# A change to a kernel

A Trainium2 kernel in Tile. Each change is traced through the code before it is run; then its result is given, and at the end why.

## The inputs

The reference program's inputs, by name, type and shape:

~~~text
L0_attn_u: float32 [4, 2048, 512]
L0_attn_W_omega: float32 [64, 512]
L0_attn_b_omega: float32 [64]
L0_attn_W_zeta: float32 [64, 512]
L0_attn_b_zeta: float32 [64]
L0_attn_W_B: float32 [128, 512]
L0_attn_b_B: float32 [128]
L0_attn_C: float32 [512, 128]
L0_attn_D_mat: float32 [512, 512]
L0_ffn_W_r: float32 [512, 512]
L0_ffn_W_k: float32 [512, 512]
L0_ffn_W_v: float32 [512, 512]
L0_ffn_mu_r: float32 [512]
L0_ffn_mu_k: float32 [512]
L0_c: float32 [4, 512]
L0_wmod: float32 [512, 3072]
~~~

## The kernel

This version passes the check below.

~~~python
from contextlib import ExitStack
import concourse.bass as bass
import concourse.tile as tile
from concourse import mybir
from concourse.bass import ts
from concourse.masks import make_identity
from concourse._compat import with_exitstack
F32 = mybir.dt.float32
AF = mybir.ActivationFunctionType
ALU = mybir.AluOpType
PSUM = bass.MemoryType.PSUM
DRAM = bass.MemoryType.DRAM
DT = 0.01
OMEGA_MIN = 0.0001
OMEGA_MAX = 100.0
GATE_MIN = 0.25
EPS = 1e-5
P = 128
B, T, D, M = 4, 2048, 512, 64
KC = D // P
W = 256
NT = W // P
Q = B // 2
L = 8
NB = T // W
NCH = W // L
QC = Q * NCH
SA, CM, CA, SB, CB = range(5)
class Unit:
    def __init__(self, i):
        self.s, self.b = divmod(i, B)
        self.t0 = self.s * W
        self.tag = f"{self.s}_{self.b}"
@with_exitstack
def adaln_layer_kernel(ctx: ExitStack, tc: tile.TileContext, x, x_t, c_t, wmod, w_gate, w_b, b_gate, b_f, c_mat, d_mat,
                       d_t, w_r, w_k, w_v, mu_r, mu_k, out):
    nc = tc.nc
    const = ctx.enter_context(tc.tile_pool(name="const", bufs=1))
    dram = ctx.enter_context(tc.tile_pool(name="dram", bufs=1, space=DRAM))
    ident = const.tile([P, P], F32, name="ident")
    make_identity(nc, ident)
    ctx.enter_context(tc.manual_schedule())
    ones = const.tile([P, P], F32, name="ones")
    neg_half = const.tile([P, NT], F32, name="neg_half")
    start = const.tile([P, 2, Q], F32, name="start")
    mod = const.tile([P, 5, KC, B], F32, name="mod")
    gb = const.tile([P, KC, B], F32, name="gb")
    d0 = const.tile([P, B, D], F32, name="d0")
    cg = const.tile([P, B, D], F32, name="cg")
    dg = const.tile([P, B, KC, D], F32, name="dg")
    wgb = const.tile([P, B, KC, 4 * M], F32, name="wgb")
    wvb = const.tile([P, B, KC, D], F32, name="wvb")
    bias = const.tile([P, 2, B], F32, name="bias")
    rs = const.tile([P, B, T // P], F32, name="rs")
    now_f = const.tile([P, B, 2, KC], F32, name="now_f")
    prev_f = const.tile([P, B, 2, KC], F32, name="prev_f")
    first_f = const.tile([P, B, 2, KC], F32, name="first_f")
    carry = const.tile([P, B, KC], F32, name="carry")
    wr = const.tile([P, KC, D], F32, name="wr")
    wk = const.tile([P, KC, D], F32, name="wk")
    bcol = const.tile([P, 2], F32, name="bcol")
    mus = const.tile([P, 2, KC], F32, name="mus")
    omus = const.tile([P, 2, KC], F32, name="omus")
    musm = const.tile([P, 2, KC], F32, name="musm")
    ga = const.tile([P, KC, B], F32, name="ga")
    off = const.tile([P, KC, B], F32, name="off")
    d0c = const.tile([P, KC, B], F32, name="d0c")
    spare = const.tile([P, 1], F32, name="spare")
    ct = const.tile([P, KC, B], F32, name="ct")
    sig = const.tile([P, KC, B], F32, name="sig")
    st = const.tile([P, KC, B], F32, name="st")
    p1 = ctx.enter_context(tc.tile_pool(name="p1", bufs=1))
    p2 = ctx.enter_context(tc.tile_pool(name="p2", bufs=2))
    p3 = ctx.enter_context(tc.tile_pool(name="p3", bufs=3))
    ps1 = ctx.enter_context(tc.tile_pool(name="ps1", bufs=1, space=PSUM))
    ps2 = ctx.enter_context(tc.tile_pool(name="ps2", bufs=2, space=PSUM))
    ps3 = ctx.enter_context(tc.tile_pool(name="ps3", bufs=3, space=PSUM))
    def room_transposed(u):
        return p3.tile([P, KC, W], F32, tag="xt", name=f"xt_{u.tag}")
    def load_transposed(u, t, queue=nc.sync):
        for n in range(NT):
            queue.dma_start(t[:, :, ts(n, P)], x_t[u.b, u.t0 // P + n])
    def load_natural(u, t, queue=nc.sync):
        queue.dma_start(t, x[u.b, u.t0 : u.t0 + W, :].rearrange("(n p) d -> p n d", p=P))
    def tile_stats(src, mv, name):
        stats = p2.tile([P, 6], F32, tag="stats", name=f"stats_{name}")
        nc.vector.bn_stats(stats, src)
        nc.vector.bn_aggr(mv, stats)
    y_of = {}
    class Part:
        def __init__(self, s, q0, nq, pre, f):
            self.s, self.q0, self.nq, self.qc = s, q0, nq, nq * NCH
            self.pre, self.f = (
                t.rearrange("p (j l q c) -> p j l q c", j=2, l=L, q=nq) for t in (pre, f)
            )
            self.tag = f"{s}_{q0}"
    parts_of = {}
    def part(s, q):
        if s not in parts_of:
            pre, f = (
                p2.tile([P, 2 * L * QC], F32, tag=tag, name=f"{tag}_{s}") for tag in ("pre", "f")
            )
            if s == 0:
                n = 2 * L * NCH
                parts_of[s] = [Part(s, h, 1, pre[:, ts(h, n)], f[:, ts(h, n)]) for h in range(Q)]
            else:
                parts_of[s] = [Part(s, 0, Q, pre, f)] * Q
        return parts_of[s][q]
    class Gates:
        def __init__(self, unit):
            self.u = unit
            self.r = rs[:, unit.b, unit.t0 // P : unit.t0 // P + NT]
        def load(self):
            self.xs = []
            for n in range(NT):
                t = p3.tile([P, D], F32, tag="xs", name=f"xs_{self.u.tag}_{n}")
                nc.sync.dma_start(t, x[self.u.b, self.u.t0 + n * P : self.u.t0 + (n + 1) * P, :])
                self.xs.append(t)
        def norm_dve(self):
            tag = self.u.tag
            mv = p2.tile([P, NT, 2], F32, tag="mv", name=f"mv_a{tag}")
            for n in range(NT):
                tile_stats(self.xs[n], mv[:, n, :], f"a{tag}_{n}")
            var = p2.tile([P, NT], F32, tag="var", name=f"var_{tag}")
            nc.vector.tensor_scalar_add(var, mv[:, :, 1], EPS)
            nc.gpsimd.tensor_tensor(self.r, var, neg_half, ALU.pow)
        def norm(self, junk=False):
            tag = self.u.tag
            mean = p2.tile([P, NT], F32, tag="nmean", name=f"nmean_{tag}")
            var = p2.tile([P, NT], F32, tag="var", name=f"var_{tag}")
            to = self.xs
            if junk:
                t = p1.tile([P, 2, W], F32, tag="g", name=f"junk_{tag}")
                to = [t.rearrange("p i w -> p (i w)")] * NT
            for n, (t, src) in enumerate(zip(to, self.xs)):
                nc.scalar.activation(t, src, AF.Identity, scale=-1.0 / D, accum_out=mean[:, n : n + 1])
            for n, (t, src) in enumerate(zip(to, self.xs)):
                nc.scalar.activation(
                    t, src if junk else t, AF.Square, scale=1.0 if junk else -float(D), bias=mean[:, n : n + 1],
                    accum_out=var[:, n : n + 1],
                )
            nc.gpsimd.tensor_scalar(var, var, 1.0 / D, EPS, ALU.mult, ALU.add)
            nc.gpsimd.tensor_tensor(self.r, var, neg_half, ALU.pow)
        def send(self, queue=nc.sync):
            self.row = dram.tile([W], F32, tag=f"st{self.u.tag}", name=f"st_{self.u.tag}")
            queue.dma_start(self.row.rearrange("(n p) -> p n", p=P), self.r)
        def load_t(self):
            self.xt = room_transposed(self.u)
            load_transposed(self.u, self.xt)
        def spread(self, queue=nc.sync):
            self.bc = p2.tile([P, W], F32, tag="bc", name=f"bc_{self.u.tag}")
            queue.dma_start(self.bc, self.row.unsqueeze(0).broadcast_to([P, W]))
        def diagonal(self, room):
            self.diag = room
            for n in range(NT):
                nc.vector.tensor_scalar_mul(self.diag[:, ts(n, P)], ident, self.r[:, n : n + 1])
        def spread_now(self):
            self.bc = p2.tile([P, W], F32, tag="bc", name=f"bc_{self.u.tag}")
            pb = ps3.tile([P, W], F32, tag="px", name=f"pb_{self.u.tag}")
            for n in range(NT):
                nc.tensor.matmul(pb[:, ts(n, P)], ones, self.diag[:, ts(n, P)], start=True, stop=True)
            nc.scalar.copy(self.bc, pb)
        def project(self):
            u = self.u
            b = u.b
            self.pg = ps1.tile([P, 2, W], F32, tag="pg", name=f"pg_{u.tag}")
            for i in range(2):
                for k in range(KC):
                    nc.tensor.matmul(
                        self.pg[:, i, :], wgb[:, b, k, ts(i, P)], self.xt[:, k, :], start=(k == 0), stop=(k == KC - 1)
                    )
        def multiply(self):
            self.g = p1.tile([P, 2, W], F32, tag="g", name=f"g_{self.u.tag}")
            nc.vector.tensor_mul(self.g, self.pg, self.bc.unsqueeze(1).broadcast_to([P, 2, W]))
        def deliver(self, share=False):
            u, g = self.u, self.g
            s, b = u.s, u.b
            q, hs = b // 2, slice((b % 2) * M, (b % 2) * M + M)
            to = part(s, q)
            for i, dst in enumerate((to.pre, to.f)):
                for j in range(2):
                    src = slice(j * M, j * M + M)
                    there = dst[hs, j, :, q - to.q0, :].rearrange("p l c -> p c l")
                    here = g[src, i, :].rearrange("p (c l) -> p c l", l=L)
                    if share and i == 1:
                        nc.vector.tensor_scalar_add(there, here, bias[src, i, b : b + 1])
                    else:
                        nc.scalar.activation(there, here, AF.Identity, bias=bias[src, i, b : b + 1])
    def scan(s, q=0):
        to = part(s, q)
        pre, f, nq, qc = to.pre, to.f, to.nq, to.qc
        n_soft = nq * W
        env = {}
        def place(pool, tag, name, n, width):
            return pool.tile([P, width], F32, tag=tag, name=f"{name}_{to.tag}")[:, :n]
        def soften_act():
            o, z = (pre[:, j].rearrange("p l q c -> p (l q c)") for j in range(2))
            t = env["t"] = place(p1, "soft", "soft", n_soft, Q * W)
            nc.scalar.activation(t, o, AF.Abs)
            nc.scalar.activation(t, t, AF.Exp, scale=-1.0)
            nc.scalar.activation(z, z, AF.Exp)
            nc.scalar.activation(t, t, AF.Ln, bias=1.0)
        def soften(lo, hi):
            t = env["t"][:, lo:hi]
            o, z = (pre[:, j].rearrange("p l q c -> p (l q c)")[:, lo:hi] for j in range(2))
            nc.vector.scalar_tensor_tensor(o, o, 0.0, t, ALU.max, ALU.add)
            nc.vector.tensor_scalar(o, o, OMEGA_MIN, OMEGA_MAX, ALU.max, ALU.min)
            nc.vector.scalar_tensor_tensor(o, o, DT, o, ALU.mult, ALU.mult)
            nc.vector.tensor_scalar(t, o, DT, 1.0, ALU.mult, ALU.add)
            nc.vector.scalar_tensor_tensor(z, z, 1.0, t, ALU.add, ALU.mult)
            nc.vector.reciprocal(z, z)
        def at(kind, l):
            return pre[:, kind, l].rearrange("p q c -> p (q c)")
        def both(l):
            return f[:, :, l].rearrange("p i q c -> p i (q c)")
        cols = []
        def chunk_step(l):
            new = place(p2, "new", f"new{l}", 6 * qc, 6 * QC).rearrange("p (i j n) -> p i j n", i=2, j=3)
            gl, al = at(0, l), at(1, l)
            if l == 0:
                nc.scalar.copy(new[:, 0, 0], al)
                nc.scalar.copy(new[:, 1, 1], al)
                nc.scalar.copy(new[:, :, 2], both(0))
                nc.vector.tensor_scalar_mul(new[:, 1, 0], al, DT)
                nc.vector.scalar_tensor_tensor(new[:, 0, 1], al, -1.0, gl, ALU.mult, ALU.mult)
                cols.append(new)
                return
            prev = cols[-1]
            uv = place(p1, "uv", f"uv{l}", 6 * qc, 6 * QC).rearrange("p (i j n) -> p i j n", i=2, j=3)
            gv = place(p1, "gv", f"gv{l}", 3 * qc, 3 * QC).rearrange("p (j n) -> p j n", j=3)
            nc.vector.tensor_mul(
                uv.rearrange("p i j n -> p (i j) n"),
                prev.rearrange("p i j n -> p (i j) n"),
                al.unsqueeze(1).broadcast_to([P, 6, qc]),
            )
            nc.vector.tensor_mul(gv, uv[:, 1], gl.unsqueeze(1).broadcast_to([P, 3, qc]))
            nc.vector.scalar_tensor_tensor(new[:, 1], uv[:, 0], DT, uv[:, 1], ALU.mult, ALU.add)
            nc.vector.tensor_sub(new[:, 0], uv[:, 0], gv)
            nc.vector.tensor_add(new[:, :, 2, :], new[:, :, 2, :], both(l))
            cols.append(new)
        levels = []
        def join(v):
            if v == 0:
                levels.append(cols[-1])
            low = levels[-1].rearrange("p i j (n two) -> p i j n two", two=2)
            n = qc >> (v + 1)
            early, late = low[:, :, :, :, 0], low[:, :, :, :, 1]
            up, tmp = (
                place(p1, tag, f"{tag}_{v}", 6 * n, width).rearrange("p (i j n) -> p i j n", i=2, j=3)
                for tag, width in ((f"up{v}", 6 * (QC >> (v + 1))), ("uptmp", 3 * QC))
            )
            for i, dst in enumerate((up, tmp)):
                nc.vector.tensor_mul(
                    dst,
                    early[:, i].unsqueeze(1).broadcast_to([P, 2, 3, n]),
                    late[:, :, i, :].unsqueeze(2).broadcast_to([P, 2, 3, n]),
                )
            nc.vector.tensor_add(
                up.rearrange("p i j n -> p (i j) n"),
                up.rearrange("p i j n -> p (i j) n"),
                tmp.rearrange("p i j n -> p (i j) n"),
            )
            nc.vector.tensor_add(up[:, :, 2, :], up[:, :, 2, :], late[:, :, 2, :])
            levels.append(up)
        def apply(dst, m, state, n):
            pr = place(p1, "pr", f"pr{len(levels)}", 4 * n, 2 * QC).rearrange("p (i j n) -> p i j n", i=2, j=2)
            nc.vector.tensor_mul(pr, m[:, :, 0:2], state.unsqueeze(1).broadcast_to([P, 2, 2, n]))
            nc.vector.tensor_add(pr[:, :, 0, :], pr[:, :, 0, :], pr[:, :, 1, :])
            nc.vector.tensor_add(dst, pr[:, :, 0, :], m[:, :, 2])
        def fall_start():
            sts = env["sts"] = place(p1, "sts", "sts", 2 * qc, 2 * QC).rearrange("p (i n) -> p i n", i=2)
            sc = sts.rearrange("p i (q c) -> p i q c", q=nq)
            state = start[:, :, to.q0 : to.q0 + nq]
            nc.vector.tensor_copy(sc[:, :, :, 0], state)
            apply(state, levels.pop(), sc[:, :, :, 0], nq)
        def fall():
            m = levels.pop().rearrange("p i j (n two) -> p i j n two", two=2)[:, :, :, :, 0]
            n = qc >> (len(levels) + 1)
            step = qc // n
            by = env["sts"].rearrange("p i (n r) -> p i n r", r=step)
            apply(by[:, :, :, step // 2], m, by[:, :, :, 0], n)
        def state_step(l):
            prev = env["sts"] if l == 0 else both(l - 1)
            now = both(l)
            uv, uf = (
                place(p1, tag, f"{tag}_{l}", 2 * qc, 2 * QC).rearrange("p (i n) -> p i n", i=2) for tag in ("uv2", "uf2")
            )
            gv = place(p1, "gv2", f"gv2_{l}", qc, QC)
            nc.vector.tensor_mul(uv, prev, at(1, l).unsqueeze(1).broadcast_to([P, 2, qc]))
            nc.vector.tensor_mul(gv, uv[:, 1], at(0, l))
            nc.vector.tensor_add(uf, uv, now)
            nc.vector.tensor_sub(now[:, 0], uf[:, 0], gv)
            nc.vector.scalar_tensor_tensor(now[:, 1], uv[:, 0], DT, uf[:, 1], ALU.mult, ALU.add)
        def by_batch():
            if s not in y_of:
                y_of[s] = p2.tile([P, B, W], F32, tag="y", name=f"y_{s}")
            for q in range(nq):
                for i in range(2):
                    t = pre[:, i].rearrange("p l q c -> p (l q c)")[:, ts(q, W)]
                    nc.scalar.copy(t.rearrange("p (c l) -> p l c", l=L), f[:, i, :, q, :])
                    for r in range(2):
                        nc.sync.dma_start(y_of[s][ts(i, M), 2 * (to.q0 + q) + r, :], t[ts(r, M), :])
        depth = NCH.bit_length() - 1
        part_cost = 1.0 if nq == Q else 0.58
        steps = (
            [(lambda h=h: soften(h * W, (h + 1) * W), 3.5) for h in range(nq)]
            + [(lambda l=l: chunk_step(l), (1.8 if l else 0.7) * part_cost) for l in range(L)]
            + [(lambda v=v: join(v), 1.0 * part_cost) for v in range(depth)]
            + [(fall_start, 0.8 * part_cost)]
            + [(fall, 0.6 * part_cost) for v in range(depth)]
            + [(lambda l=l: state_step(l), 1.25 * part_cost) for l in range(L)]
        )
        return [(soften_act, 0), None] + steps + [None, (by_batch, 0)]
    class Finish:
        def __init__(self, unit):
            self.u, self.tag = unit, f"c{unit.tag}"
        def room(self):
            self.x = p3.tile([P, NT, D], F32, tag="x", name=f"x_{self.u.tag}")
        def load(self):
            u = self.u
            if not hasattr(self, "x"):
                self.room()
                load_natural(u, self.x)
            if not hasattr(self, "h"):
                self.h = room_transposed(u)
                load_transposed(u, self.h)
        def shift(self):
            xt = self.x
            nc.gpsimd.tensor_tensor(xt, xt, d0[:, self.u.b, :].unsqueeze(1).broadcast_to([P, NT, D]), ALU.add)
        def direct(self, n):
            u = self.u
            pd = ps3.tile([P, D], F32, tag="px", name=f"pd_{self.tag}_{n}")
            for k in range(KC):
                nc.tensor.matmul(pd, self.h[:, k, ts(n, P)], dg[:, u.b, k, :], start=(k == 0), stop=(k == KC - 1))
            return pd
        def add_direct(self, n, pd):
            u, xt = self.u, self.x[:, n, :]
            r = rs[:, u.b, u.t0 // P + n : u.t0 // P + n + 1]
            nc.vector.scalar_tensor_tensor(xt, pd, r, xt, ALU.mult, ALU.add)
        def products(self):
            self.pd = [self.direct(n) for n in range(NT)]
        def add_products(self):
            for n in range(NT):
                self.add_direct(n, self.pd[n])
        pd = None
        row = None
        def states(self, n):
            u = self.u
            pc = ps3.tile([P, D], F32, tag="px", name=f"pc_{self.tag}_{n}")
            if self.row is not None:
                pick = ident[:B, u.b : u.b + 1].broadcast_to([B, P])
                nc.tensor.matmul(pc, pick, self.row, start=True, stop=False)
            nc.tensor.matmul(pc, y_of[u.s][:, u.b, ts(n, P)], cg[:, u.b, :], start=(self.row is None), stop=True)
            return pc
        def attend(self, between):
            xt = self.x
            mv = p2.tile([P, NT, 2], F32, tag="mv", name=f"mv_{self.tag}")
            for n in range(NT):
                pd = self.direct(n) if self.pd is None else None
                pc = self.states(n)
                if pd is not None:
                    self.add_direct(n, pd)
                nc.vector.tensor_add(xt[:, n, :], xt[:, n, :], pc)
                tile_stats(xt[:, n, :], mv[:, n, :], f"{self.tag}_{n}")
                if n == 0:
                    between()
            rstd = p2.tile([P, NT], F32, tag="rstd", name=f"rstd_{self.tag}")
            nmr = p2.tile([P, NT], F32, tag="nmr", name=f"nmr_{self.tag}")
            nc.vector.tensor_scalar_add(rstd, mv[:, :, 1], EPS)
            nc.vector.tensor_scalar_mul(nmr, mv[:, :, 0], -1.0)
            nc.gpsimd.tensor_tensor(rstd, rstd, neg_half, ALU.pow)
            nc.gpsimd.tensor_tensor(nmr, nmr, rstd, ALU.mult)
            self.xn = p1.tile([P, NT, D], F32, tag="xn", name=f"xn_{self.tag}")
            for n in range(NT):
                nc.scalar.activation(
                    self.xn[:, n, :], xt[:, n, :], AF.Identity, bias=nmr[:, n : n + 1], scale=rstd[:, n : n + 1]
                )
        def mix(self, between):
            xn, b = self.xn, self.u.b
            mixed = self.mixed = p1.tile([P, 2, KC, W], F32, tag="mixed", name=f"mixed_{self.tag}")
            edge = p2.tile([P, 2, KC], F32, tag="edge", name=f"edge_{self.tag}")
            if self.u.s == 0:
                nc.gpsimd.tensor_copy(edge, first_f[:, b])
            else:
                nc.gpsimd.tensor_tensor(
                    edge, prev_f[:, b], carry[:, b, :].unsqueeze(1).broadcast_to([P, 2, KC]), ALU.mult
                )
            pts = []
            for g in range(KC // 2):
                pt = ps2.tile([P, 2, W], F32, tag="pt", name=f"pt_{self.tag}_{g}")
                for j in range(2):
                    for n in range(NT):
                        nc.tensor.transpose(pt[:, j, ts(n, P)], xn[:, n, ts(2 * g + j, P)], ident)
                pts.append(pt)
            for i in (1, 0):
                for k in (0, 2, 1, 3):
                    pt, m = pts[k // 2][:, k % 2, :], mixed[:, i, k, :]
                    nc.scalar.activation(
                        m, pt, AF.Identity, bias=mod[:, SB, k, b : b + 1], scale=now_f[:, b, i, k : k + 1]
                    )
                    nc.vector.scalar_tensor_tensor(
                        m[:, 1:], pt[:, : W - 1], prev_f[:, b, i, k : k + 1], m[:, 1:], ALU.mult, ALU.add
                    )
                nc.gpsimd.tensor_tensor(mixed[:, i, :, 0], mixed[:, i, :, 0], edge[:, i, :], ALU.add)
                if i == 1:
                    between()
            for g, pt in enumerate(pts):
                nc.vector.tensor_copy(carry[:, b, 2 * g : 2 * g + 2], pt[:, :, W - 1])
        def key(self):
            mixed = self.mixed
            act = self.act = p1.tile([P, KC, W], F32, tag="act", name=f"act_{self.tag}")
            for e in range(KC // 2):
                pk = ps2.tile([P, 2, W], F32, tag="pm", name=f"pk_{self.tag}_{e}")
                for j in range(2):
                    for k in range(KC):
                        nc.tensor.matmul(
                            pk[:, j, :], wk[:, k, ts(2 * e + j, P)], mixed[:, 1, k, :],
                            start=(k == 0), stop=(k == KC - 1),
                        )
                a = act[:, 2 * e : 2 * e + 2, :]
                nc.scalar.activation(a, pk, AF.Relu)
                nc.scalar.activation(a, a, AF.Square)
        def receptance(self):
            mixed = self.mixed
            self.r = []
            for n in range(NT):
                pr = ps2.tile([P, D], F32, tag="pm", name=f"pr_{self.tag}_{n}")
                for k in range(KC):
                    nc.tensor.matmul(pr, mixed[:, 0, k, ts(n, P)], wr[:, k, :], start=(k == 0), stop=(k == KC - 1))
                r = p2.tile([P, D], F32, tag="r", name=f"r_{self.tag}_{n}")
                nc.scalar.activation(r, pr, AF.Sigmoid)
                self.r.append(r)
        def value(self, between):
            act, xt, u = self.act, self.x, self.u
            for n in range(NT):
                pv = ps2.tile([P, D], F32, tag="pm", name=f"pv_{self.tag}_{n}")
                for k in range(KC):
                    nc.tensor.matmul(pv, act[:, k, ts(n, P)], wvb[:, u.b, k, :], start=(k == 0), stop=(k == KC - 1))
                r = self.r[n]
                nc.vector.tensor_mul(r, pv, r)
                nc.vector.tensor_add(r, r, xt[:, n, :])
                nc.sync.dma_start(out[u.b, u.t0 + n * P : u.t0 + (n + 1) * P, :], r)
                if n == 0:
                    between()
    fin = [Finish(Unit(i)) for i in range(NB * B)]
    gts = [Gates(Unit(i)) for i in range(NB * B)]
    def wmod_to(dst, j, pieces=1):
        n = KC // pieces
        for h in range(pieces):
            nc.sync.dma_start(
                dst[:, h * n : (h + 1) * n, :],
                wmod[h * n * P : (h + 1) * n * P, ts(j, D)].rearrange("(k p) n -> p k n", p=P),
            )
        return dst
    def weights_to(dst, src, queue):
        queue.dma_start(dst, src.rearrange("(k p) n -> p k n", p=P))
    side = []
    def take(budget):
        if side and side[0] is None:
            side.pop(0)
        while side and side[0] is not None and budget > 0:
            f, cost = side.pop(0)
            f()
            budget -= cost
    for f in fin[:3]:
        f.room()
    for i in (0, 2, 1):
        gts[i].xt = room_transposed(gts[i].u)
    fin[0].h, fin[1].h = gts[0].xt, gts[1].xt
    for i in range(3):
        gts[i].xs = [fin[i].x[:, n, :] for n in range(NT)]
    def load_both(i):
        load_natural(gts[i].u, fin[i].x)
        load_transposed(gts[i].u, gts[i].xt)
    wraw = p1.tile([P, KC, 2, 2 * M], F32, tag="xn", name="wraw")
    mixed_room = p1.tile([P, 2, KC, W], F32, tag="mixed", name="dt_room")
    dt = mixed_room.rearrange("p i k w -> p (i k w)").rearrange("p (k n) -> p k n", k=KC)
    dn, wn = wr, wvb[:, 3]
    room = p2.tile([P, B, W], F32, tag="y", name="room").rearrange("p b w -> p (b w)")
    cn = room[:, :D].rearrange("p (k n) -> p k n", k=KC)
    d0row = room[:B, D:]
    nc.sync.dma_start(ct, c_t.rearrange("(k p) b -> p k b", p=P))
    wm_ca = wmod_to(wvb[:, 0], 1, pieces=4)
    for i, src in enumerate((w_gate, w_b)):
        weights_to(wraw[:, :, i, :], src, nc.scalar)
    nc.scalar.dma_start(bcol[:, 0], b_gate.rearrange("j m -> (j m)"))
    nc.scalar.dma_start(bcol[:, 1], b_f.rearrange("j m -> (j m)"))
    for i, mu in enumerate((mu_r, mu_k)):
        nc.scalar.dma_start(mus[:, i, :], mu.rearrange("(k p) -> p k", p=P))
    nc.vector.memset(ones, 1.0)
    nc.vector.memset(neg_half, -0.5)
    nc.vector.memset(start, 0.0)
    nc.scalar.activation(sig, ct, AF.Sigmoid)
    nc.vector.tensor_mul(st, ct, sig)
    load_both(0)
    wm_sa = wmod_to(wvb[:, 1], 0)
    load_both(1)
    wm_ga = wmod_to(wvb[:, 2], 2)
    def mod_cols(wm, name):
        pt = ps2.tile([P, KC, B], F32, tag="pt", name=name)
        for e in range(KC):
            for k in range(KC):
                nc.tensor.matmul(pt[:, e, :], wm[:, k, ts(e, P)], st[:, k, :], start=(k == 0), stop=(k == KC - 1))
        return pt
    def gate_cols(dst, pt, name):
        sgn = const.tile([P, KC, B], F32, name=f"sgn{name}")
        nc.vector.tensor_scalar(sgn, pt, 0.0, 2.0, ALU.is_ge, ALU.mult)
        nc.vector.tensor_scalar_sub(sgn, sgn, 1.0)
        nc.vector.tensor_mul(dst, pt, sgn)
        nc.vector.tensor_scalar_max(dst, dst, GATE_MIN)
        nc.vector.tensor_mul(dst, dst, sgn)
    def shared_products(b):
        pw = ps2.tile([P, 4 * M], F32, tag="pm", name=f"pw{b}")
        for k in range(KC):
            nc.tensor.matmul(
                pw, mod[:, CM, k, b : b + 1].broadcast_to([P, P]), wraw[:, k].rearrange("p i n -> p (i n)"),
                start=(k == 0), stop=(k == KC - 1),
            )
        return pw
    def shared_weights(b, pw):
        for k in range(KC):
            nc.vector.scalar_tensor_tensor(
                wgb[:, b, k, :], wraw[:, k].rearrange("p i n -> p (i n)"), mod[:, CA, k, b : b + 1], pw,
                ALU.mult, ALU.subtract,
            )
    def pick(dst, row, b):
        nc.tensor.matmul(dst, ident[:B, b : b + 1].broadcast_to([B, P]), row, start=True, stop=True)
    def d_scaled(b):
        pc = ps3.tile([P, D], F32, tag="px", name=f"pca{b}")
        pick(pc, carow[:B, :], b)
        nc.vector.tensor_mul(dg[:, b], dn, pc.unsqueeze(1).broadcast_to([P, KC, D]))
    class Turn:
        def __init__(self, dst, src, scale, b, shift=None, name=""):
            self.dst, self.src, self.scale, self.b, self.shift, self.name = dst, src, scale, b, shift, name
        def rows(self):
            for e in range(KC):
                a, b = self.dst[:, e, :], self.b
                if self.shift is None:
                    nc.scalar.mul(a, self.src[:, e, :], self.scale[:, e, b : b + 1])
                else:
                    nc.scalar.activation(
                        a, self.src[:, e, :], AF.Identity, scale=self.scale[:, e, b : b + 1],
                        bias=self.shift[:, e, b : b + 1],
                    )
        def turn(self):
            self.pts = [
                ps2.tile([P, D], F32, tag="pt" if k < 2 else "pm", name=f"turn_{self.name}{self.b}_{k}")
                for k in range(KC)
            ]
            for k, pt in enumerate(self.pts):
                for e in range(KC):
                    nc.tensor.transpose(pt[:, ts(e, P)], self.dst[:, e, ts(k, P)], ident)
        def keep(self):
            for k, pt in enumerate(self.pts):
                nc.scalar.copy(self.dst[:, k, :], pt)
    class TurnC:
        def __init__(self, b):
            self.b = b
            self.nat = cg[:, b, :].rearrange("p (k n) -> p k n", k=KC)
        def rows(self):
            for e in range(KC):
                nc.scalar.mul(self.nat[:, e, :], cn[:, e, :], ga[:, e, self.b : self.b + 1])
        def turn(self):
            self.pt = ps2.tile([P, D], F32, tag="pt", name=f"turn_c{self.b}")
            for e in range(KC):
                nc.tensor.transpose(self.pt[:, ts(e, P)], self.nat[:, e, :], ident)
        def keep(self):
            nc.scalar.copy(cg[:, self.b, :], self.pt)
    def shift_factors():
        nc.gpsimd.tensor_scalar(omus, mus, -1.0, 1.0, ALU.mult, ALU.add)
        nc.gpsimd.tensor_scalar(musm, mus, 1.0, 0.0, ALU.subtract, ALU.add)
        for b in range(B):
            scale = mod[:, CB, :, b].unsqueeze(1).broadcast_to([P, 2, KC])
            shift = mod[:, SB, :, b].unsqueeze(1).broadcast_to([P, 2, KC])
            nc.gpsimd.tensor_tensor(now_f[:, b], mus, scale, ALU.mult)
            nc.gpsimd.tensor_tensor(prev_f[:, b], omus, scale, ALU.mult)
            nc.gpsimd.tensor_tensor(first_f[:, b], musm, shift, ALU.mult)
    def shift_rows():
        for b in range(B):
            pr = ps3.tile([P, D], F32, tag="px", name=f"pd0_{b}")
            pick(pr, d0row, b)
            nc.scalar.copy(d0[:, b, :], pr)
    pr = ps2.tile([P, D], F32, tag="pm", name="pca_rows")
    for k in range(KC):
        nc.tensor.matmul(pr[:B, :], st[:, k, :], wm_ca[:, k, :], start=(k == 0), stop=(k == KC - 1))
    carow = p2.tile([P, D], F32, tag="r", name="carow")
    nc.scalar.activation(carow[:B, :], pr[:B, :], AF.Identity, bias=1.0)
    nc.scalar.activation(spare, neg_half[:, :1], AF.Exp)
    weights_to(dn, d_mat, nc.scalar)
    weights_to(dt, d_t, nc.scalar)
    weights_to(cn, c_mat, nc.scalar)
    weights_to(wn, w_v, nc.scalar)
    pt = ps2.tile([P, KC, B], F32, tag="pt", name="pca_cols")
    for k in range(KC):
        nc.tensor.transpose(pt[:, k, :], carow[:B, ts(k, P)], ident[:B, :B])
    nc.vector.tensor_copy(mod[:, CA], pt)
    nc.vector.tensor_scalar_mul(mod[:, CM], mod[:, CA], 1.0 / D)
    gts[0].norm_dve()
    for b in range(2):
        shared_weights(b, shared_products(b))
    gts[0].diagonal(cg[:, 0, :W])
    gts[0].spread_now()
    nc.vector.tensor_copy(mod[:, SA], mod_cols(wm_sa, "psa"))
    load_natural(gts[2].u, fin[2].x)
    load_transposed(gts[2].u, gts[2].xt)
    gts[3].load()
    gts[3].xt = p1.tile([P, KC, W], F32, tag="act", name="xt_3")
    load_transposed(gts[3].u, gts[3].xt)
    wm_cb = wmod_to(wvb[:, 0], 4)
    pb = ps2.tile([P, 2, B], F32, tag="pt", name="pbias")
    for i in range(2):
        for k in range(KC):
            nc.tensor.matmul(pb[:, i, :], wraw[:, k, i, :], mod[:, SA, k, :], start=(k == 0), stop=(k == KC - 1))
    gts[1].norm_dve()
    nc.vector.tensor_add(bias, pb, bcol.unsqueeze(2).broadcast_to([P, 2, B]))
    gts[1].diagonal(cg[:, 1, :W])
    gts[0].project()
    gts[0].multiply()
    gts[0].deliver(share=True)
    gts[1].spread_now()
    gts[1].project()
    wm_sb = wmod_to(wvb[:, 1], 3)
    weights_to(wk, w_k, nc.sync)
    gts[1].multiply()
    gts[1].deliver(share=True)
    side += scan(0, 0)
    take(0.1)
    d_scaled(0)
    d_scaled(1)
    take(3.4)
    pmean = ps3.tile([P, KC, 2, B], F32, tag="px", name="pmean")
    for e in range(KC):
        for k in range(KC):
            nc.tensor.matmul(
                pmean[:, e], dt[:, k, ts(e, P)], mod[:, SA : CM + 1, k, :], start=(k == 0), stop=(k == KC - 1)
            )
    pt = mod_cols(wm_ga, "pga")
    wm_gb = wmod_to(wvb[:, 2], 5)
    for i in (2, 3):
        gts[i].norm(junk=(i == 2))
        gts[i].send(nc.gpsimd)
    gate_cols(ga, pt, "a")
    nc.vector.tensor_mul(d0c, pmean[:, :, 0, :], ga)
    nc.vector.scalar_tensor_tensor(off, pmean[:, :, 1, :], -1.0, ga, ALU.mult, ALU.mult)
    turn_d = [Turn(dg[:, b], dg[:, b], ga, b, off, "d") for b in range(B)]
    turn_c = [TurnC(b) for b in range(B)]
    turn_v = [Turn(wvb[:, b], wn, gb, b, None, "v") for b in range(B)]
    pt = mod_cols(wm_cb, "pcb")
    turn_d[0].rows()
    turn_c[0].rows()
    take(1.6)
    nc.vector.tensor_scalar_add(mod[:, CB], pt, 1.0)
    turn_d[0].turn()
    turn_d[0].keep()
    pt = mod_cols(wm_sb, "psb")
    turn_c[0].turn()
    turn_c[0].keep()
    xt45 = wvb[:, 1].rearrange("p k d -> p (k d)").rearrange("p (i k w) -> p i k w", i=2, k=KC)
    gts[4].load()
    for i in (4, 5):
        gts[i].xt = xt45[:, i - 4]
        load_transposed(gts[i].u, gts[i].xt)
    take(4.5)
    nc.vector.tensor_copy(mod[:, SB], pt)
    shift_factors()
    gts[2].spread(nc.gpsimd)
    gts[3].spread(nc.gpsimd)
    pws = [shared_products(b) for b in (2, 3)]
    pr = ps2.tile([P, D], F32, tag="pt", name="pd0row")
    for e in range(KC):
        nc.tensor.transpose(pr[:B, ts(e, P)], d0c[:, e, :], ident)
    nc.scalar.copy(d0row, pr[:B, :])
    for f in fin[:B]:
        f.row = d0row
    pt = mod_cols(wm_gb, "pgb")
    xt67 = wvb[:, 2].rearrange("p k d -> p (k d)").rearrange("p (i k w) -> p i k w", i=2, k=KC)
    gts[5].load()
    for i in (6, 7):
        gts[i].xt = xt67[:, i - 6]
        load_transposed(gts[i].u, gts[i].xt)
    gts[4].norm()
    gts[4].send(nc.gpsimd)
    fin[0].products()
    turn_d[1].rows()
    turn_c[1].rows()
    take(7)
    gate_cols(gb, pt, "b")
    take(100)
    take(1)
    gts[5].norm()
    gts[5].send(nc.gpsimd)
    gts[6].load()
    shared_weights(2, pws[0])
    shared_weights(3, pws[1])
    fin[0].add_products()
    turn_v[0].rows()
    turn_d[1].turn()
    turn_d[1].keep()
    turn_c[1].turn()
    turn_c[1].keep()
    d_scaled(2)
    fin[0].attend(lambda: None)
    gts[2].project()
    gts[2].multiply()
    gts[2].deliver()
    gts[4].spread(nc.gpsimd)
    gts[3].project()
    gts[3].multiply()
    gts[5].spread(nc.gpsimd)
    d_scaled(3)
    weights_to(wr, w_r, nc.sync)
    gts[8].load_t()
    fin[0].mix(lambda: None)
    gts[4].project()
    turn_v[0].turn()
    gts[3].deliver()
    side += scan(0, 1)
    take(0.1)
    turn_v[0].keep()
    gts[4].multiply()
    gts[4].deliver()
    gts[6].norm()
    gts[6].send(nc.gpsimd)
    gts[7].load()
    def gates(j):
        gts[j].project()
        gts[j].multiply()
        gts[j].deliver()
    for i, f in enumerate(fin):
        at = i % B
        ahead = fin[i + 1] if i + 1 < len(fin) else None
        late = i == B - 1
        if at == B - 1:
            take(100)
        if i == 1:
            take(100)
        elif i != 2 and i + 2 < len(fin):
            fin[i + 2].load()
        if i >= 2 and i + 10 < len(gts):
            gts[i + 10].load()
        if late:
            turn_v[3].rows()
        f.key()
        turns = []
        if i == 0:
            gates(5)
            gts[6].spread(nc.gpsimd)
            gts[7].norm()
            gts[7].send(nc.gpsimd)
            gts[8].load()
            gts[8].norm()
            gts[8].send()
            turns = [turn_d[2], turn_c[2]]
        if i == 1:
            take(1)
            gates(7)
            gts[8].spread()
            gts[9].spread()
            gts[10].norm()
            gts[10].send()
            turns = [turn_d[3], turn_c[3], turn_v[1]]
        if i == 2:
            gates(9)
            fin[4].load()
            turns = [turn_v[2]]
        for t in turns:
            t.rows()
        if i >= 2 and i + 9 < len(gts):
            gts[i + 9].norm()
            gts[i + 9].send()
        if i == 0:
            a, a2, b_, c = 4.0, 0.6, 5.0, 4.0
        elif i == 1:
            a, a2, b_, c = 0, 0, 5.0, 3.0
        elif i == 2:
            a, a2, b_, c = 5.5, 1.2, 5.0, 4.0
        elif at == B - 2:
            left = sum(e[1] for e in side if e)
            a, a2, b_, c = 0.45 * left, 0.11 * left, 0.33 * left, 0.11 * left
        else:
            a, a2, b_, c = 5.5, 1.2, 4.0, 1.2
        if late:
            take(1)
            f.receptance()
            turn_v[3].turn()
            turn_v[3].keep()
            ahead.products()
            gates(11)
            ahead.add_products()
            f.value(lambda: None)
            ahead.attend(lambda: None)
            ahead.mix(fin[i + 2].shift)
            gts[i + 9].load_t()
            gts[i + 9].spread()
        else:
            take(a)
            if ahead:
                ahead.attend(lambda: take(a2))
            if i == 1:
                side += scan(1)
                take(0.1)
            take(b_)
            for t in turns:
                t.turn()
                t.keep()
            f.receptance()
            if i == 1:
                shift_rows()
            if ahead:
                ahead.mix(fin[i + 2].shift if B <= i + 2 < len(fin) else lambda: None)
            if i == 0:
                gates(6)
                gts[7].spread(nc.gpsimd)
                gts[9].load()
                gts[9].norm()
                gts[9].send()
                gts[9].load_t()
                gts[10].load()
            elif i == 1:
                gates(8)
                fin[3].load()
                gts[10].load_t()
                gts[10].spread()
                gts[11].load()
            else:
                if i + 9 < len(gts):
                    gts[i + 9].load_t()
                    gts[i + 9].spread()
                if i + 8 < len(gts):
                    gates(i + 8)
            f.value(lambda: take(c))
        if at == B - 1 and i + 8 < len(gts):
            assert not side
            side += scan(i // B + 2)
            take(0.1)
_OUT = ((B, T, D), "float32")
def kernel(**inputs):
    import numpy as _np
    import concourse.bacc as _bacc
    import concourse.tile as _tile
    from concourse import mybir as _mybir
    from concourse.bass_utils import run_bass_kernel_spmd as _run
    g = {k: _np.asarray(v) for k, v in inputs.items()}
    laid = {
        "x": g["L0_attn_u"],
        "x_t": g["L0_attn_u"].reshape(B, T // P, P, KC, P).transpose(0, 1, 4, 3, 2),
        "c_t": g["L0_c"].T,
        "wmod": g["L0_wmod"],
        "w_gate": _np.concatenate([g["L0_attn_W_omega"], g["L0_attn_W_zeta"]], axis=0).T,
        "w_b": g["L0_attn_W_B"].T,
        "b_gate": _np.stack([g["L0_attn_b_omega"], g["L0_attn_b_zeta"]]),
        "b_f": g["L0_attn_b_B"].reshape(2, M),
        "c_mat": g["L0_attn_C"],
        "d_mat": g["L0_attn_D_mat"],
        "d_t": g["L0_attn_D_mat"].T,
        "w_r": g["L0_ffn_W_r"].T,
        "w_k": g["L0_ffn_W_k"].T,
        "w_v": g["L0_ffn_W_v"],
        "mu_r": g["L0_ffn_mu_r"],
        "mu_k": g["L0_ffn_mu_k"],
    }
    nc = _bacc.Bacc("TRN2", target_bir_lowering=False, num_devices=1)
    arrays, args = {}, []
    for name, a in laid.items():
        a = _np.ascontiguousarray(a)
        arrays[f"in_{name}_dram"] = a
        args.append(nc.dram_tensor(f"in_{name}_dram", a.shape, _mybir.dt.from_np(a.dtype), kind="ExternalInput").ap())
    dt = _mybir.dt.from_np(_np.dtype(_OUT[1]))
    args.append(nc.dram_tensor("out_0_dram", _OUT[0], dt, kind="ExternalOutput").ap())
    with _tile.TileContext(nc) as tc:
        adaln_layer_kernel(tc, *args)
    r = _run(nc, [arrays], core_ids=[0])
    return r.results[0]["out_0_dram"]
~~~

## The check

Each version is built for the chip and then run in the instruction-level simulator with its race detector on. The run must end, and the outputs must be finite and agree with the reference within bounds. A version can fail by a data race, a semaphore race, a deadlock, NaN or inf, wrong values, a read of memory that it has not written, or a refusal by the build. The simulator fills memory that was never written with NaN and refuses most reads of bytes that still belong to an earlier tile. Tile gives a tile its slot at its first write; tiles of one tag take their slots in the order in which the code first writes them, while other ready work may be reordered; a deadlock over slots is found when the kernel is built.

## Change 1, to the kernel above

~~~diff
--- before.py
+++ after.py
@@ -43,7 +43,8 @@
     ones = const.tile([P, P], F32, name="ones")
     neg_half = const.tile([P, NT], F32, name="neg_half")
     start = const.tile([P, 2, Q], F32, name="start")
-    mod = const.tile([P, 5, KC, B], F32, name="mod")
+    mod_by_piece = const.tile([P, KC, 5, B], F32, name="mod")
+    mod = mod_by_piece.rearrange("p k i b -> p i k b")
     gb = const.tile([P, KC, B], F32, name="gb")
     d0 = const.tile([P, B, D], F32, name="d0")
     cg = const.tile([P, B, D], F32, name="cg")
@@ -66,6 +67,7 @@
     off = const.tile([P, KC, B], F32, name="off")
     d0c = const.tile([P, KC, B], F32, name="d0c")
     spare = const.tile([P, 1], F32, name="spare")
+    carow = const.tile([B, D], F32, name="carow")
     ct = const.tile([P, KC, B], F32, name="ct")
     sig = const.tile([P, KC, B], F32, name="sig")
     st = const.tile([P, KC, B], F32, name="st")
@@ -218,9 +220,10 @@
             new = place(p2, "new", f"new{l}", 6 * qc, 6 * QC).rearrange("p (i j n) -> p i j n", i=2, j=3)
             gl, al = at(0, l), at(1, l)
             if l == 0:
-                nc.scalar.copy(new[:, 0, 0], al)
-                nc.scalar.copy(new[:, 1, 1], al)
-                nc.scalar.copy(new[:, :, 2], both(0))
+                copy = nc.vector.tensor_copy if s == 0 else nc.scalar.copy
+                copy(new[:, 0, 0], al)
+                copy(new[:, 1, 1], al)
+                copy(new[:, :, 2], both(0))
                 nc.vector.tensor_scalar_mul(new[:, 1, 0], al, DT)
                 nc.vector.scalar_tensor_tensor(new[:, 0, 1], al, -1.0, gl, ALU.mult, ALU.mult)
                 cols.append(new)
@@ -483,24 +486,36 @@
     wm_ca = wmod_to(wvb[:, 0], 1, pieces=4)
     for i, src in enumerate((w_gate, w_b)):
         weights_to(wraw[:, :, i, :], src, nc.scalar)
-    nc.scalar.dma_start(bcol[:, 0], b_gate.rearrange("j m -> (j m)"))
-    nc.scalar.dma_start(bcol[:, 1], b_f.rearrange("j m -> (j m)"))
-    for i, mu in enumerate((mu_r, mu_k)):
-        nc.scalar.dma_start(mus[:, i, :], mu.rearrange("(k p) -> p k", p=P))
     nc.vector.memset(ones, 1.0)
     nc.vector.memset(neg_half, -0.5)
     nc.vector.memset(start, 0.0)
     nc.scalar.activation(sig, ct, AF.Sigmoid)
     nc.vector.tensor_mul(st, ct, sig)
+    nc.scalar.dma_start(bcol[:, 0], b_gate.rearrange("j m -> (j m)"))
+    nc.scalar.dma_start(bcol[:, 1], b_f.rearrange("j m -> (j m)"))
+    for i, mu in enumerate((mu_r, mu_k)):
+        nc.scalar.dma_start(mus[:, i, :], mu.rearrange("(k p) -> p k", p=P))
     load_both(0)
     wm_sa = wmod_to(wvb[:, 1], 0)
     load_both(1)
+    weights_to(dn, d_mat, nc.sync)
+    weights_to(dt, d_t, nc.sync)
     wm_ga = wmod_to(wvb[:, 2], 2)
-    def mod_cols(wm, name):
-        pt = ps2.tile([P, KC, B], F32, tag="pt", name=name)
-        for e in range(KC):
-            for k in range(KC):
-                nc.tensor.matmul(pt[:, e, :], wm[:, k, ts(e, P)], st[:, k, :], start=(k == 0), stop=(k == KC - 1))
+    def rows_of(left, right, n, name):
+        pr = ps2.tile([P, D], F32, tag="pm", name=f"rows_{name}")
+        for k in range(KC):
+            nc.tensor.matmul(pr[:n, :], left(k), right[:, k, :], start=(k == 0), stop=(k == KC - 1))
+        return pr[:n, :]
+    def mod_rows(wm, name, to=None, plus=0.0):
+        pr = rows_of(lambda k: st[:, k, :], wm, B, name)
+        row = p2.tile([P, D], F32, tag="r", name=f"row_{name}")[:B, :] if to is None else to
+        nc.scalar.activation(row, pr, AF.Identity, bias=plus)
+        return row
+    def turned(row, name):
+        n = row.shape[0]
+        pt = ps2.tile([P, KC, n], F32, tag="pt", name=f"cols_{name}")
+        for k in range(KC):
+            nc.tensor.transpose(pt[:, k, :], row[:, ts(k, P)], ident[:n, :n])
         return pt
     def gate_cols(dst, pt, name):
         sgn = const.tile([P, KC, B], F32, name=f"sgn{name}")
@@ -525,9 +540,11 @@
             )
     def pick(dst, row, b):
         nc.tensor.matmul(dst, ident[:B, b : b + 1].broadcast_to([B, P]), row, start=True, stop=True)
-    def d_scaled(b):
+    def scale_rows(b):
         pc = ps3.tile([P, D], F32, tag="px", name=f"pca{b}")
-        pick(pc, carow[:B, :], b)
+        pick(pc, carow, b)
+        return pc
+    def d_scaled(b, pc):
         nc.vector.tensor_mul(dg[:, b], dn, pc.unsqueeze(1).broadcast_to([P, KC, D]))
     class Turn:
         def __init__(self, dst, src, scale, b, shift=None, name=""):
@@ -580,19 +597,9 @@
             pr = ps3.tile([P, D], F32, tag="px", name=f"pd0_{b}")
             pick(pr, d0row, b)
             nc.scalar.copy(d0[:, b, :], pr)
-    pr = ps2.tile([P, D], F32, tag="pm", name="pca_rows")
-    for k in range(KC):
-        nc.tensor.matmul(pr[:B, :], st[:, k, :], wm_ca[:, k, :], start=(k == 0), stop=(k == KC - 1))
-    carow = p2.tile([P, D], F32, tag="r", name="carow")
-    nc.scalar.activation(carow[:B, :], pr[:B, :], AF.Identity, bias=1.0)
+    mod_rows(wm_ca, "ca", carow, 1.0)
     nc.scalar.activation(spare, neg_half[:, :1], AF.Exp)
-    weights_to(dn, d_mat, nc.scalar)
-    weights_to(dt, d_t, nc.scalar)
-    weights_to(cn, c_mat, nc.scalar)
-    weights_to(wn, w_v, nc.scalar)
-    pt = ps2.tile([P, KC, B], F32, tag="pt", name="pca_cols")
-    for k in range(KC):
-        nc.tensor.transpose(pt[:, k, :], carow[:B, ts(k, P)], ident[:B, :B])
+    pt = turned(carow, "ca")
     nc.vector.tensor_copy(mod[:, CA], pt)
     nc.vector.tensor_scalar_mul(mod[:, CM], mod[:, CA], 1.0 / D)
     gts[0].norm_dve()
@@ -600,105 +607,118 @@
         shared_weights(b, shared_products(b))
     gts[0].diagonal(cg[:, 0, :W])
     gts[0].spread_now()
-    nc.vector.tensor_copy(mod[:, SA], mod_cols(wm_sa, "psa"))
+    pw = shared_products(2)
+    row = mod_rows(wm_sa, "sa")
+    shared_weights(2, pw)
     load_natural(gts[2].u, fin[2].x)
     load_transposed(gts[2].u, gts[2].xt)
+    wm_gb = wmod_to(wvb[:, 0], 5)
+    weights_to(cn, c_mat, nc.sync)
+    wm_cb = wmod_to(wvb[:, 1], 4)
     gts[3].load()
     gts[3].xt = p1.tile([P, KC, W], F32, tag="act", name="xt_3")
     load_transposed(gts[3].u, gts[3].xt)
-    wm_cb = wmod_to(wvb[:, 0], 4)
+    gts[0].project()
+    gts[1].norm_dve()
+    gts[1].diagonal(cg[:, 1, :W])
+    nc.vector.tensor_copy(mod[:, SA], turned(row, "sa"))
+    pcs = [scale_rows(0)]
     pb = ps2.tile([P, 2, B], F32, tag="pt", name="pbias")
     for i in range(2):
         for k in range(KC):
             nc.tensor.matmul(pb[:, i, :], wraw[:, k, i, :], mod[:, SA, k, :], start=(k == 0), stop=(k == KC - 1))
-    gts[1].norm_dve()
+    gts[0].multiply()
     nc.vector.tensor_add(bias, pb, bcol.unsqueeze(2).broadcast_to([P, 2, B]))
-    gts[1].diagonal(cg[:, 1, :W])
-    gts[0].project()
-    gts[0].multiply()
     gts[0].deliver(share=True)
+    pcs.append(scale_rows(1))
     gts[1].spread_now()
     gts[1].project()
-    wm_sb = wmod_to(wvb[:, 1], 3)
-    weights_to(wk, w_k, nc.sync)
+    d_scaled(0, pcs[0])
     gts[1].multiply()
     gts[1].deliver(share=True)
     side += scan(0, 0)
     take(0.1)
-    d_scaled(0)
-    d_scaled(1)
+    weights_to(wk, w_k, nc.sync)
+    weights_to(wn, w_v, nc.sync)
+    d_scaled(1, pcs[1])
+    gts[2].norm_dve()
+    gts[2].send(nc.gpsimd)
+    pc = scale_rows(2)
     take(3.4)
-    pmean = ps3.tile([P, KC, 2, B], F32, tag="px", name="pmean")
-    for e in range(KC):
-        for k in range(KC):
-            nc.tensor.matmul(
-                pmean[:, e], dt[:, k, ts(e, P)], mod[:, SA : CM + 1, k, :], start=(k == 0), stop=(k == KC - 1)
-            )
-    pt = mod_cols(wm_ga, "pga")
-    wm_gb = wmod_to(wvb[:, 2], 5)
-    for i in (2, 3):
-        gts[i].norm(junk=(i == 2))
-        gts[i].send(nc.gpsimd)
-    gate_cols(ga, pt, "a")
+    pr = rows_of(lambda k: mod_by_piece[:, k, SA : CM + 1, :].rearrange("p i b -> p (i b)"), dt, 2 * B, "mean")
+    row = p2.tile([P, D], F32, tag="r", name="row_mean")[: 2 * B, :]
+    nc.scalar.copy(row, pr)
+    rowa = mod_rows(wm_ga, "ga")
+    wm_sb = wmod_to(wvb[:, 2], 3)
+    pmean = turned(row, "mean").rearrange("p k (i b) -> p k i b", i=2)
+    pta = turned(rowa, "ga")
+    gts[3].norm()
+    gts[3].send(nc.gpsimd)
+    take(0.5)
+    gate_cols(ga, pta, "a")
     nc.vector.tensor_mul(d0c, pmean[:, :, 0, :], ga)
     nc.vector.scalar_tensor_tensor(off, pmean[:, :, 1, :], -1.0, ga, ALU.mult, ALU.mult)
     turn_d = [Turn(dg[:, b], dg[:, b], ga, b, off, "d") for b in range(B)]
     turn_c = [TurnC(b) for b in range(B)]
     turn_v = [Turn(wvb[:, b], wn, gb, b, None, "v") for b in range(B)]
-    pt = mod_cols(wm_cb, "pcb")
     turn_d[0].rows()
     turn_c[0].rows()
-    take(1.6)
-    nc.vector.tensor_scalar_add(mod[:, CB], pt, 1.0)
+    row = mod_rows(wm_gb, "gb")
+    turn_d[1].rows()
+    turn_c[1].rows()
+    ptb = turned(row, "gb")
+    row = mod_rows(wm_cb, "cb")
+    take(2)
+    gate_cols(gb, ptb, "b")
     turn_d[0].turn()
     turn_d[0].keep()
-    pt = mod_cols(wm_sb, "psb")
+    pt = turned(row, "cb")
     turn_c[0].turn()
     turn_c[0].keep()
+    row = mod_rows(wm_sb, "sb")
+    take(2.2)
+    nc.vector.tensor_scalar_add(mod[:, CB], pt, 1.0)
+    turn_v[0].rows()
+    turn_d[1].turn()
+    turn_d[1].keep()
+    pt = turned(row, "sb")
+    turn_c[1].turn()
+    turn_c[1].keep()
     xt45 = wvb[:, 1].rearrange("p k d -> p (k d)").rearrange("p (i k w) -> p i k w", i=2, k=KC)
     gts[4].load()
     for i in (4, 5):
         gts[i].xt = xt45[:, i - 4]
         load_transposed(gts[i].u, gts[i].xt)
-    take(4.5)
+    take(2.2)
     nc.vector.tensor_copy(mod[:, SB], pt)
     shift_factors()
     gts[2].spread(nc.gpsimd)
     gts[3].spread(nc.gpsimd)
-    pws = [shared_products(b) for b in (2, 3)]
     pr = ps2.tile([P, D], F32, tag="pt", name="pd0row")
     for e in range(KC):
         nc.tensor.transpose(pr[:B, ts(e, P)], d0c[:, e, :], ident)
     nc.scalar.copy(d0row, pr[:B, :])
     for f in fin[:B]:
         f.row = d0row
-    pt = mod_cols(wm_gb, "pgb")
     xt67 = wvb[:, 2].rearrange("p k d -> p (k d)").rearrange("p (i k w) -> p i k w", i=2, k=KC)
     gts[5].load()
     for i in (6, 7):
         gts[i].xt = xt67[:, i - 6]
         load_transposed(gts[i].u, gts[i].xt)
+    turn_v[0].turn()
+    turn_v[0].keep()
     gts[4].norm()
     gts[4].send(nc.gpsimd)
+    pw = shared_products(3)
     fin[0].products()
-    turn_d[1].rows()
-    turn_c[1].rows()
-    take(7)
-    gate_cols(gb, pt, "b")
     take(100)
     take(1)
     gts[5].norm()
     gts[5].send(nc.gpsimd)
     gts[6].load()
-    shared_weights(2, pws[0])
-    shared_weights(3, pws[1])
+    shared_weights(3, pw)
     fin[0].add_products()
-    turn_v[0].rows()
-    turn_d[1].turn()
-    turn_d[1].keep()
-    turn_c[1].turn()
-    turn_c[1].keep()
-    d_scaled(2)
+    d_scaled(2, pc)
     fin[0].attend(lambda: None)
     gts[2].project()
     gts[2].multiply()
@@ -707,16 +727,14 @@
     gts[3].project()
     gts[3].multiply()
     gts[5].spread(nc.gpsimd)
-    d_scaled(3)
+    d_scaled(3, scale_rows(3))
     weights_to(wr, w_r, nc.sync)
     gts[8].load_t()
     fin[0].mix(lambda: None)
     gts[4].project()
-    turn_v[0].turn()
     gts[3].deliver()
     side += scan(0, 1)
     take(0.1)
-    turn_v[0].keep()
     gts[4].multiply()
     gts[4].deliver()
     gts[6].norm()
@@ -743,24 +761,24 @@
         f.key()
         turns = []
         if i == 0:
+            take(6)
             gates(5)
             gts[6].spread(nc.gpsimd)
             gts[7].norm()
             gts[7].send(nc.gpsimd)
             gts[8].load()
-            gts[8].norm()
-            gts[8].send()
             turns = [turn_d[2], turn_c[2]]
         if i == 1:
             take(1)
             gates(7)
             gts[8].spread()
-            gts[9].spread()
-            gts[10].norm()
-            gts[10].send()
+            gts[9].norm_dve()
+            gts[9].send()
+            gts[10].load()
             turns = [turn_d[3], turn_c[3], turn_v[1]]
         if i == 2:
             gates(9)
+            gts[10].spread()
             fin[4].load()
             turns = [turn_v[2]]
         for t in turns:
@@ -769,7 +787,7 @@
             gts[i + 9].norm()
             gts[i + 9].send()
         if i == 0:
-            a, a2, b_, c = 4.0, 0.6, 5.0, 4.0
+            a, a2, b_, c = 1.5, 0.6, 5.0, 4.0
         elif i == 1:
             a, a2, b_, c = 0, 0, 5.0, 3.0
         elif i == 2:
@@ -811,16 +829,17 @@
             if i == 0:
                 gates(6)
                 gts[7].spread(nc.gpsimd)
+                gts[8].norm()
+                gts[8].send()
                 gts[9].load()
-                gts[9].norm()
-                gts[9].send()
                 gts[9].load_t()
-                gts[10].load()
             elif i == 1:
                 gates(8)
                 fin[3].load()
+                gts[9].spread()
+                gts[10].norm_dve()
+                gts[10].send()
                 gts[10].load_t()
-                gts[10].spread()
                 gts[11].load()
             else:
                 if i + 9 < len(gts):
~~~

### Trace

1. The diff, in order.
 - `mod` becomes a view of `mod_by_piece` [P, KC, 5, B], 320 bytes as before.
 - `carow` moves from p2 tag "r" to a const tile [4, 512].
 - `chunk_step(0)` copies on VectorE when `s == 0`.
 - The bcol/mus DMAs move later. `dn`, `dt`, `cn` and `wn` move to the sync queue, in new places.
 - `mod_cols` becomes `mod_rows` (PSUM "pm", SBUF "r") plus `turned` (PSUM "pt").
 - `d_scaled` takes its "px" tile as an argument.
 - The prelude is reordered: wm_gb goes to `wvb[:, 0]`, wm_cb to `wvb[:, 1]`, wm_sb to `wvb[:, 2]`. `pmean` is formed as rows. Unit 2 uses `norm_dve`. Turns d1, c1 and v0 come earlier, and so do `shared_weights(2)` and `pw` 3.
 - Loop trips 0 to 2: `take(6)` is added, `a` is 1.5, and the norm and send of units 8, 9 and 10 and the spread of units 9 and 10 move. Units 9 and 10 use `norm_dve`.

2. SBUF bytes per partition, each tile padded to 32.
 - const: d0, cg, wr, wk 32768; dg 32768; wvb 32768; wgb 16384; small tiles 2880 (ident and ones 1024, mod 320, now/prev/first 384, rs 256, the rest 896). Sum 117568.
 - p1: g 2048, soft 2048, uv 1536, gv 768, up0 to up4 1504, uptmp 768, pr/sts/uv2/uf2 2048, gv2 256, xn 4096, mixed 8192, act 4096. Sum 27360.
 - p2: stats 32, pre and f 8192, mv/nmean/var 96, bc 1024, new 1536, y 4096, rstd/nmr/edge 96, r 2048. Sum 17120, twice 34240.
 - p3: xt 4096, xs 2048, x 4096, three times 30720.
 - Old total 209888. `carow` adds 2048, giving 211936. The Trainium skill's page "SBUF — State Buffer" gives 224 KiB less 16 KiB of scratch, about 208 KiB. The remainder is about 900 bytes, so it fits, narrowly.

3. Does the `mod` view keep its meaning? `mod[:, CM, k, b : b + 1]` still selects piece k of CM, now at offset k·20 + 4 + b. Every writer shares the one view, and so does every reader but the mean rows. `mod_by_piece[:, k, SA : CM + 1, :]` is 8 adjacent elements ordered (i b), a [128, 8] stationary operand. With `dt[:, k, :]` of 512 columns the output is [8, 512], one bank. `turned` gives [P, 4, 8] through `ident[:8, :8]`, and the `(i b)` split recovers pmean[:, e, i, b]. The sum over k is the same as before. Both halves exist by then: CA and CM are written after `turned(carow)`, SA before pbias.

4. Are the other rows right? `mod_rows` computes st.T @ wm as [4, 512]; the transposes give column e·128+p at [p, e], which is what `mod_cols` gave. The 1.0 goes into carow, and CB still adds 1.0 at its copy. The transposes in one bank accumulate nothing, so clearing has_written bits harms nothing. `gate_cols` has one PSUM input per VectorE instruction, and so do `d0c` and `off`.

5. The wvb rooms.
 - `wvb[:, 0]`: wm_ca read by rows_ca; wm_gb loaded after that call and read by rows_gb; then `turn_v[0].rows()` overwrites it.
 - `wvb[:, 1]`: wm_sa, rows_sa, wm_cb, rows_cb, then xt45.
 - `wvb[:, 2]`: wm_ga, rows_ga, wm_sb, rows_sb, then xt67.
 - `wvb[:, 3]`: wn is loaded before the first `turn_v` reads it.
 Each old reader is issued before its overwriter. `dn` in wr is read by `d_scaled(3, scale_rows(3))` just before `weights_to(wr, w_r, nc.sync)`. `dt` is read by the mean rows before fin[0] writes "mixed".

6. PSUM "px", three slots: pb_0, pca0, pca1, then pb_1 takes pb_0's slot after its ScalarE copy. pca2 needs one of pca0, pca1 and pb_1 freed, and `d_scaled(0, pcs[0])` is already issued. `fin[0].products()` then takes two tiles while pca2 stays held. Does anything want a fourth? The scan steps between use no PSUM. `fin[0].add_products()` and `d_scaled(2, pc)` come before `attend` asks for pc tiles. No cycle.

7. PSUM "pm": pw2 and rows_sa are live together, two slots, and pw1 is already consumed by `shared_weights(1)`. Then mean, ga, gb, cb, each drained by a ScalarE instruction issued at once. `turn_d[0].turn()` takes two after rows_gb and rows_cb are copied out. pw3 is held across `products()` and `take(100)`, where no other pm tile is opened.

8. PSUM "pt": pmean and pta are live together. ptb takes one of their slots, and the readers of both, `gate_cols(ga, pta, "a")`, `d0c` and `off`, precede it. `gate_cols(gb, ptb, "b")` comes before `turn_d[0].turn()`, which wants both slots. cb is copied to CB before `turn_d[1].turn()`; sb is copied to SB before pd0row and `turn_v[0].turn()`. Every request for two slots finds its predecessors' readers already queued.

9. Tag "r", two slots: sa; mean and ga; gb after `turned(row, "mean")`; cb after `turned(rowa, "ga")`; sb after `turned(row, "gb")`. All are read by PE before `receptance`. This closes.

10. The sync queue: could a blocked DMA hold one that its releaser needs? wm_gb waits for rows_ca and wm_cb for rows_sa, which needs wm_sa and pw2 only, both earlier. wm_sb waits for rows_ga, which needs wm_ga and, through PE order, dt; both were queued before. The second xs tile of unit 4 waits for `gts[3].norm()`, whose xs was loaded before. The second xs tile of unit 5 waits for `gts[4].norm()`, which needs nothing queued after it. xt4/xt5 wait for rows_cb, xt6/xt7 for rows_sb. No ring.

11. Early compute order. VectorE: norm 1, diagonal 1, SA copy, multiply 0, bias add, deliver 0. PE: project 0, turned sa, pca0, pbias, pca1, pb_1, project 1. The SA copy needs turned sa, which needs the row on ScalarE, after unit 0's bc copy. project 1 waits for multiply 0 because pg has one slot, and that needs nothing behind it. bcol is written before the bias add.

12. The takes for scan(0, 0): 0.1 runs soften_act; 3.4 runs soften; 0.5 runs chunks 0 and 1; 2 runs chunks 2 and 3; 2.2 runs 4 to 6; 2.2 runs chunk 7 and two joins; 100 stops at the None; 1 runs by_batch. Thus the part of y_0 that fin[0] reads is filled before `fin[0].attend`. Scan(0, 1) costs 22.1 and trip 0 offers 6 + 1.5 + 0.6 + 5 + 4, so `take(100)` and `take(1)` in trip 1 finish it before `fin[2].attend`. The VectorE copies for l = 0 have equal shapes and SBUF operands.

13. Unit 2's x must survive for fin[2]. `norm_dve` only reads `fin[2].x`, as the removed junk form did. Units 9 and 10 likewise read loaded xs; mv, stats and var recycle behind readers already issued. `self.r` is complete before send.

14. Loop rooms. bc: spread 6, spread 7, spread 8 after gates(7), spread 9 after gates(8), spread 10 after gates(9), spread 11, then gates(10). At most two are held. xs: 8 normed before 9 loads, 9 before 10, 10 before 11. Each send comes before its spread on the same row tile. xt: unit 9 waits for fin[1].h (attend in trip 0), fin[3].h for fin[2].h (attend in trip 1), unit 10 for unit 8 (gates(8)), fin[4].h for unit 9 (gates(9)). All are issued earlier. `turn_v[1]` and `turn_v[2]` overwrite xt45 and xt67 after gates 5 and 7.

15. wraw in "xn" is last read by `shared_weights(3, pw)`, before `fin[0].attend` writes xn. cg diagonals 0 and 1 are read by spread_now before `turn_c` rows overwrite them.

16. No fault was found. The riskiest new access is pca2, held across `fin[0].products()`; it closes at `d_scaled(2, pc)` before `attend`. SBUF is tight, with about 900 bytes left. The forecast is a pass.

Verdict before the run: it passes the check (chance of passing: 87 in 100).

### Result

The version passed the check. It also gave the right result on a Trainium2 chip.

## Why change 1 passed

A near version deadlocked:

~~~text
DeadlockException: Deadlock detected!
Tile turn_d0_3_448 (needed by I-461, InstMatmult from kernel.py::569) is waiting for a slot of tag 'pm' of pool 'ps2' (bufs=2); all of that tag's slots are held by pw3_351, turn_d0_2_447.
Tile xs_1_1_1_606 (needed by I-607, InstDMACopy from kernel.py::119) is waiting for a slot of tag 'xs' of pool 'p3' (bufs=3); all of that tag's slots are held by xs_1_0_0_551, xs_1_0_1_553, xs_1_1_0_604.
If the tiles on a line above must be live at the same time, raise bufs= for their tag or give some of them another tag.
  line 888, in kernel: with _tile.TileContext(nc) as tc:
~~~

From that version to this one:

~~~diff
--- before.py
+++ after.py
@@ -639,5 +639,4 @@
     side += scan(0, 0)
     take(0.1)
-    wm_sb = wmod_to(wvb[:, 2], 3)
     weights_to(wk, w_k, nc.sync)
     weights_to(wn, w_v, nc.sync)
@@ -651,7 +650,7 @@
     nc.scalar.copy(row, pr)
     rowa = mod_rows(wm_ga, "ga")
+    wm_sb = wmod_to(wvb[:, 2], 3)
     pmean = turned(row, "mean").rearrange("p k (i b) -> p k i b", i=2)
     pta = turned(rowa, "ga")
-    pw = shared_products(3)
     gts[3].norm()
     gts[3].send(nc.gpsimd)
@@ -711,4 +710,5 @@
     gts[4].norm()
     gts[4].send(nc.gpsimd)
+    pw = shared_products(3)
     fin[0].products()
     take(100)
@@ -762,4 +762,5 @@
         turns = []
         if i == 0:
+            take(6)
             gates(5)
             gts[6].spread(nc.gpsimd)
@@ -767,6 +768,4 @@
             gts[7].send(nc.gpsimd)
             gts[8].load()
-            gts[8].norm()
-            gts[8].send()
             turns = [turn_d[2], turn_c[2]]
         if i == 1:
@@ -774,10 +773,11 @@
             gates(7)
             gts[8].spread()
-            gts[9].spread()
-            gts[10].norm_dve()
-            gts[10].send()
+            gts[9].norm_dve()
+            gts[9].send()
+            gts[10].load()
             turns = [turn_d[3], turn_c[3], turn_v[1]]
         if i == 2:
             gates(9)
+            gts[10].spread()
             fin[4].load()
             turns = [turn_v[2]]
@@ -788,5 +788,5 @@
             gts[i + 9].send()
         if i == 0:
-            a, a2, b_, c = 4.0, 0.6, 5.0, 4.0
+            a, a2, b_, c = 1.5, 0.6, 5.0, 4.0
         elif i == 1:
             a, a2, b_, c = 0, 0, 5.0, 3.0
@@ -830,14 +830,15 @@
                 gates(6)
                 gts[7].spread(nc.gpsimd)
+                gts[8].norm()
+                gts[8].send()
                 gts[9].load()
-                gts[9].norm_dve()
-                gts[9].send()
                 gts[9].load_t()
-                gts[10].load()
             elif i == 1:
                 gates(8)
                 fin[3].load()
+                gts[9].spread()
+                gts[10].norm_dve()
+                gts[10].send()
                 gts[10].load_t()
-                gts[10].spread()
                 gts[11].load()
             else:
~~~

The change reorders many users of PSUM tag 'pm', which has two slots. Each `Turn.turn` opens two 'pm' tiles and frees them only at `keep`, so no other 'pm' tile may be live across a turn when it can be freed only by code behind that turn. `pw = shared_products(3)` is freed late, by `shared_weights(3, pw)` after `take(100)`. Here it is issued after `turn_d[0]`, `turn_d[1]` and `turn_v[0]` have each run `turn` and `keep`, just before `fin[0].products()`, which uses 'px'. Nothing opens 'pm' before `shared_weights(3, pw)`.

The near version issued it after `pta = turned(rowa, "ga")`, ahead of those turns. The message names the result: `turn_d0_3_448` waits while `pw3_351` and `turn_d0_2_447` hold both slots. `pw3` could be freed only by code behind that turn.

The `xs_1_1_1_606` line is likely downstream. It needs `gts[4].norm()`, whose ScalarE work stands behind `turn_d[0].keep()`.

The slot count and release order come from the code and the message. The moves of `wm_sb` and of units 8 to 10 are not named by the message, and what each does alone is not run.

The trace in hindsight. Step 7 decided it: it gives `turn_d[0].turn()` both 'pm' slots and finds `pw3` held only where "no other pm tile is opened". It passes over rows_sb, `turn_d[1]` and `turn_v[0]`, but their code order supports the same finding.

Step 1 is false where it says turns come earlier "and so do `shared_weights(2)` and `pw` 3". `shared_products(3)` moved later, from before pd0row to after `gts[4].send(nc.gpsimd)`.

The recounts hold: 209888 + 2048 = 211936 bytes, about 900 left; scan(0, 1) costs 22.118.

Step 16 ranks pca2 as riskiest; the near run shows the 'pm' hold of `pw3` was at least as exposed. The pass settles the SBUF fit and the slot doubts of steps 6 to 10 and 14.

To carry over. When a change moves the producer of a PSUM tile whose reader comes much later, list every tile of its tag opened between the two. With two slots, a helper that holds two of them at once must lie wholly outside that span when the tile can be freed only by code behind the helper.
